# A change to a kernel

A Trainium2 kernel in raw Bass. Each change is traced through the code before it is run; then its result is given, and at the end why.

## The inputs

The reference program's inputs, by name, type and shape:

~~~text
x: float32 [32, 256, 256]
ctx_2048: float32 [32, 77, 512]
g_xattn: float32 [1]
g_ffn: float32 [1]
L0_xattn_w_qkv: float32 [768, 256]
L0_xattn_w_proj: float32 [256, 256]
L0_xattn_b_proj: float32 [256]
L0_ffn_router_gate: float32 [256, 8]
L0_ffn_gate_w: float32 [8, 256, 1024]
L0_ffn_up_w: float32 [8, 256, 1024]
L0_ffn_down_w: float32 [8, 1024, 256]
~~~

## The kernel

This version passes the check below. Parts that the changes do not touch are left out, as marked.

~~~python
import concourse.bass as bass
from concourse import mybir
from contextlib import ExitStack
F32, F16, BF16, I32, U16 = mybir.dt.float32, mybir.dt.float16, mybir.dt.bfloat16, mybir.dt.int32, mybir.dt.uint16
ALU = mybir.AluOpType
ACT = mybir.ActivationFunctionType
AX = mybir.AxisListType.X
B, N, C, NC = 32, 256, 256, 77
H, D = 16, 16
NK = NC + N
T = B * N
E, I, K = 8, 1024, 2
# ... lines 13 to 17 left out
BITS, CUTS = 30, 14
ROW = C + 4
WPIECE = 6 * 512
WS = 64.0
EPS = 1e-5
KP = 336
# ... lines 24 to 36 stand in the diff
    if isinstance(b.n, int):
        return sum(max(0, min(B, b.n + k)) for k in steps)
    return b.n * len(USES) + sum(steps)
class At:
    def __init__(self, n, half, par):
        self.n, self.half, self.par = n, half, par
    def shift(self, k):
        return At(self.n + k, self.half + (self.par + k) // 2, (self.par + k) % 2)
# ... lines 45 to 50 left out
def due(b, h, slot):
    if slot % H != h:
        return None
    n = b.shift(-(slot // H))
    return None if isinstance(n.n, int) and not 0 <= n.n < B else n
def head_due(b, h, lag):
    s = (h - lag) % H
    n = due(b, h, s + lag)
    return n and (n, s)
def place(s):
    return s // 4, s % 4 // 2, s % 2
def settle(eng, waits_over):
    eng.sem_inc(waits_over, 1)
def wait(eng, sem, value):
    if isinstance(value, int) and value <= 0:
        return
    eng.wait_ge(sem, value)
def flamingo_block(nc, x, ctx_kT, ctx, g_xattn, g_ffn, wqkvT, wprojT, b_proj, router_w, gate_w, up_w, down_w, out):
    slots = nc.dram_tensor("slots", [E * REGION + TS, ROW], F32).ap()
    wsplit = nc.dram_tensor("wsplit", [4 * E, 128, WPIECE], F16).ap()
    q_turn = nc.dram_tensor("q_turn", [2, 8, D, 3, 2 * N], F16).ap()
    k_turn = nc.dram_tensor("k_turn", [2, 8, D, 3, 2 * KP], F16).ap()
    max_turn = nc.dram_tensor("max_turn", [2, 4, 2, 2 * N], F16).ap()
    ctx_stack = ExitStack()
    with ctx_stack:
        def sb(name, shape, dt=F32):
            return ctx_stack.enter_context(nc.sbuf_tensor(name, shape, dt))
        def sem(name):
            return ctx_stack.enter_context(nc.semaphore(name))
        bank = [ctx_stack.enter_context(nc.psum_tensor(f"pair{i}", [128, 2, 512], F32)) for i in range(2)]
        self_ps = ctx_stack.enter_context(nc.psum_tensor("self_ps", [128, 512], F32))
        ctx_ps = ctx_stack.enter_context(nc.psum_tensor("ctx_ps", [128, 512], F32))
        o_ps = ctx_stack.enter_context(nc.psum_tensor("o_ps", [128, 512], F32))
        misc = ctx_stack.enter_context(nc.psum_tensor("misc", [128, 512], F32))
        ident = sb("ident", [128, 128])
        tri = sb("tri", [128, 128], F16)
        ones16 = sb("ones16", [128, 128], F16)
# ... lines 88 to 92 left out
        before = sb("before", [128, 8, 8])
        slot_num = sb("slot_num", [128, 2])
        tok_of = sb("tok_of", [128, 2])
        tokTi = sb("tokTi", [128, 512], I32)
# ... lines 97 to 109 stand in the diff
        xr = sb("xr", [128, 2, 2, 256])
        stats = sb("stats", [128, 2, 6])
        mv1 = sb("mv1", [128, 2, 2])
# ... lines 113 to 118 left out
        row = sb("row", [128, 2, 2, ROW])
# ... lines 120 to 132 left out
        sel = sb("sel", [128, 2, 8], F16)
        seen = sb("seen", [128, 8], F16)
# ... lines 135 to 165 left out
        count = sb("count", [128, 1])
# ... lines 167 to 189 left out
        wst = sb("wst", [128, 2, 3, 512])
        wout = sb("wout", [128, 2, 6, 512], F16)
        wb0 = sb("wb0", [128, 4, WPIECE], F16)
        with ExitStack() as att_stack:
            def att(name, shape, dt=F32):
                return att_stack.enter_context(nc.sbuf_tensor(name, shape, dt))
            qst = att("qst", [128, 2, 4, 2, N], F16)
            kst = att("kst", [128, 2, 4, 2, KP], F16)
# ... lines 198 to 222 left out
        s_const = sem("const_loaded")
        s_made = sem("const_made")
        s_pmade = sem("pool_const_made")
        s_tanh = sem("tanh_done")
        sp_waits_over, pool_waits_over, dve_waits_over = sem("sp_waits_over"), sem("pool_waits_over"), sem("dve_waits_over")
# ... lines 228 to 233 left out
        q_saved, k_saved = sem("q_saved"), sem("k_saved")
        q_stacked = [sem("q_stacked0"), sem("q_stacked1")]
        k_stacked = [sem("k_stacked0"), sem("k_stacked1")]
        max_saved = [sem("max_saved0"), sem("max_saved1")]
        max_in = [sem("max_rows_in0"), sem("max_rows_in1")]
        s_w = [sem("w_loaded0"), sem("w_loaded1")]
        s_xr = [sem("residual_loaded0"), sem("residual_loaded1")]
        s_xst = [sem("x1_stored0"), sem("x1_stored1")]
        s_wst = [sem("w_stored0"), sem("w_stored1")]
# ... lines 243 to 249 stand in the diff
            sem("x_split"), sem("q_split"), sem("k_split"), sem("ctx_key_split"), sem("o_split"))
        scored, maxed = sem("scored"), sem("maxed")
        self_scored, ctx_scored, self_exp, ctx_exp = sem("self_scored"), sem("ctx_scored"), sem("self_exp"), sem("ctx_exp")
# ... lines 253 to 267 left out
        def v_view(par, k0, k1, rows=128):
            return va[0:rows, par, k0:k1, 0:H * (D + 1)].rearrange("p k (h d) -> p k h d", h=H)
        def head_rows(hp, n):
            return slice(64 * hp, 64 * hp + n)
# ... lines 272 to 283 left out
            def wait(self):
                self.eng.wait_ge(self.s, self.base + self.n)
            def rest(self):
                self.base, self.n = self.base + self.n, 0
        def batches(eng, body, chain=None):
            def part(n):
# ... lines 290 to 310 left out
        def tiles(eng, body, chain=None):
            def part(*a):
# ... lines 313 to 333 left out
        def _(sp):
# ... lines 335 to 340 left out
            def load_ctx_values(b):
                wait(sp, pv_done, 4 * (b.n - 1))
                sp.dma_start(v_view(b.par, 2, 3, NC)[:, 0, :, 0:D], ctx[bass.ds(b.n, 1), :, C:].rearrange("a k (h d) -> (a k) h d", h=H)
                             ).then_inc(s_cv[b.par], 16)
            def load_weights(b):
                e, q = b.n // 4, b.n % 4
                wait(sp, w_split, 3 * (b.n - 1))
                for k, w in enumerate((gate_w, up_w)):
                    sp.dma_start(wst[:, b.par, k].rearrange("p (k c) -> p k c", k=2),
                                 w[bass.ds(e, 1), :, bass.ds(q * 256, 256)].rearrange("a (k p) c -> p (a k) c", p=128)
                                 ).then_inc(s_w[b.par], 16)
                sp.dma_start(wst[:, b.par, 2].rearrange("p (k c) -> p k c", k=2),
                             down_w[bass.ds(e, 1), bass.ds(q * 256, 256), :].rearrange("a (k p) c -> p (a k) c", p=128)
                             ).then_inc(s_w[b.par], 16)
            def store_weights(b):
                sp.wait_ge(w_split, 3 * (b.n + 1))
                sp.dma_start(wsplit[bass.ds(b.n, 1)].rearrange("q p c -> p (q c)"),
                             wout[:, b.par].rearrange("p s c -> p (s c)")).then_inc(s_wst[b.par], 16)
            def save_q(b):
                to = q_turn[b.par].rearrange("h d m n -> (h d) m n")
                sp.wait_ge(q_split, b.n + 1)
                sp.dma_start(to[:, 0:3:2], qs[:, 0].rearrange("p c n -> p (c n)").unsqueeze(1).to_broadcast([128, 2, 2 * N])
                             ).then_inc(q_saved, 16)
                sp.dma_start(to[:, 1], qs[:, 1].rearrange("p c n -> p (c n)")).then_inc(q_saved, 16)
            def save_k(b):
# ... lines 366 to 368 left out
                settle(sp, sp_waits_over)
                sp.dma_start(to[:, 0:2], ks[:, 0].rearrange("p c n -> p (c n)").unsqueeze(1).to_broadcast([128, 2, 2 * KP])
                             ).then_inc(k_saved, 16)
# ... lines 372 to 378 stand in the diff
                    sp.dma_start(stacks[head_rows(hp, ROWS), b.par].rearrange("p a c n -> p a (c n)"),
                                 turn_[b.par].rearrange("(a h) d m n -> h (d m) a n", h=2)[hp]).then_inc(stacked[b.par], 16)
# ... lines 381 to 383 left out
            def max_rows(b, j):
                sp.wait_ge(max_saved[j % 2], 32 * b.n + 16 * (j // 2) + 16)
                sp.dma_start(qst[MAXROW:MAXROW + 65:64, b.par, j].rearrange("h c n -> h (c n)"), max_turn[b.par, j]).then_inc(max_in[j % 2], 16)
            def load_residual(b):
                wait(sp, s_xst[b.par], 16 * b.half)
                wait(sp, row_ready, b.n - 1)
                sp.dma_start(xr[:, b.par], x[bass.ds(b.n, 1)].rearrange("a (t p) c -> p (a t) c", p=128)).then_inc(s_xr[b.par], 16)
            def store_x1(b):
                sp.wait_ge(emptied, use(b, "proj") + 1)
                sp.dma_start(out[bass.ds(b.n * N, N)].rearrange("(t p) c -> p t c", p=128), xr[:, b.par]).then_inc(s_xst[b.par], 16)
            sp.dma_start(wraw[:], wqkvT.rearrange("(k p) n -> p k n", p=128)).then_inc(s_const, 16)
            for a in range(4):
# ... lines 396 to 423 stand in the diff
                    if n := due(b, h, 5):
# ... lines 425 to 431 stand in the diff
            sp.dma_start(out[T:T + TS].rearrange("(s p) c -> p s c", p=128), padrow[:, :, 0:C]).then_inc(s_dummy, 16)
            sp.dma_start(slots[E * REGION:].rearrange("(s p) c -> p s c", p=128), padrow[:]).then_inc(s_dummy, 16)
# ... lines 434 to 476 left out
        def _(pool):
# ... lines 478 to 485 left out
            chain(pool.memset(ones16[:], 1.0))
            chain(pool.memset(ones32[:], 1.0))
            chain(pool.memset(mhalf[:], -0.5))
            chain(pool.memset(seen[:], 0.0))
            chain(pool.memset(va[:], 1.0))
# ... lines 491 to 496 stand in the diff
            chain(pool.iota(iscr[:, 0:1], [[0, 1]], base=0, channel_multiplier=1))
            chain(pool.iota(iscr[:, 1:9], [[1, 8]], base=0, channel_multiplier=0))
# ... lines 499 to 502 left out
            def scatter(b, c, t):
                if (c, t) == (0, 0):
                    pool.wait_ge(idx_ready, b.n + 1)
                    settle(pool, pool_waits_over)
                pool.indirect_dma_start(out=slots[:], out_offset=bass.IndirectOffsetOnAxis(ap=idx[:, b.par, c, t:t + 1], axis=0),
                                        in_=row[:, b.par, t], in_offset=None).then_inc(s_scat[b.par], 16)
            def split(high, low, src, made, done, count):
                pool.tensor_copy(high, src).then_inc(made, 1)
                pool.wait_ge(made, count)
                pool.tensor_tensor(low, src, high, ALU.subtract).then_inc(done, 1)
            def split_x(b):
                pool.wait_ge(emptied, use(b, "x") + 1)
                if not (isinstance(b.n, int) and b.n == 0):
                    pool.wait_ge(filled, use(b.prev(), "v") + 1)
                settle(pool, pool_waits_over)
                split(xTh[:].rearrange("p k t -> p (k t)"), xTl[:].rearrange("p k t -> p (k t)"), xT[:], x_high, x_split, b.n + 1)
            def split_q(b):
                pool.wait_ge(emptied, use(b, "q") + 1)
                wait(pool, q_saved, 32 * b.n)
                settle(pool, pool_waits_over)
                split(qs[:, 0].rearrange("p c n -> p (c n)"), qs[:, 1].rearrange("p c n -> p (c n)"), qf[:], q_high, q_split, b.n + 1)
            def split_k(b):
# ... lines 525 to 527 left out
                settle(pool, pool_waits_over)
                split(ks[:, 0, :, 0:N], ks[:, 1, :, 0:N], src, k_high, k_split, b.n + 1)
            def split_ctx_k(b):
                pool.wait_ge(s_ck[b.par], 16 * (b.half + 1))
                wait(pool, k_saved, 32 * b.n)
                settle(pool, pool_waits_over)
                split(ks[:, 0, :, N:NK], ks[:, 1, :, N:NK], ckraw[:, b.par], ck_high, ck_split, b.n + 1)
            def split_o(b):
                pool.wait_ge(emptied, use(b, "o") + 1)
                if not (isinstance(b.n, int) and b.n == 0):
# ... lines 538 to 572 stand in the diff
                        if n := due(b, h, SCATTER[k]):
                            scatter(n, k // 2, k % 2)
            batches(pool, body)
# ... lines 576 to 578 left out
            def add_tile(t):
                pool.wait_ge(y_out, t.n + 1)
                wait(pool, s_add, 32 * t.n)
                settle(pool, pool_waits_over)
# ... lines 583 to 591 left out
            add_tile(at(HOLD))
            with pool.Fori(HOLD // 2, (NT - 1) // 2) as i:
                for j in (1, 2):
# ... lines 595 to 601 stand in the diff
                act.wait_ge(filled, use(b, name) + 1)
                src = misc[0:rows, 0:cols]
                last = act.copy(dst, src) if scale is None else act.mul(dst, src, scale)
                last.then_inc(emptied, 1)
            def body(b):
                for h in range(H):
                    if bh := head_due(b, h, 0):
                        n, s = bh
                        g = n.n * H + s
                        act.wait_ge(self_scored, g + 1)
                        wait(act, pv_done, 4 * n.n + s // 4 - 1)
                        act.activation(p[:, s % 8, 0:2].rearrange("p k q -> p (k q)"), self_ps[:], ACT.Exp).then_inc(self_exp, 1)
                    if n := due(b, h, USES["x"] + 1):
                        wait(act, x_split, n.n)
                        take(n, "x", xT[:])
                    if n := due(b, h, USES["q"] + 1):
                        wait(act, q_split, n.n)
                        take(n, "q", qf[:])
                    if n := due(b, h, USES["k"] + 1):
                        wait(act, k_split, n.n)
                        take(n, "k", kf[:])
                    if n := due(b, h, USES["v"] + 1):
                        act.wait_ge(filled, use(n, "v") + 1)
                        wait(act, pv_done, 4 * (n.n - 1))
                        act.copy(v_view(n.par, 0, 2)[:, :, :, 0:D], misc[:].rearrange("p (t h d) -> p t h d", t=2, h=H)).then_inc(emptied, 1)
                    for j in range(4):
                        if n := due(b, h, USES[f"neg{j}"] + 1):
# ... lines 629 to 632 left out
                            take(n, f"neg{j}", negs[:, j % 2], rows=8, cols=128, scale=1.0 / MSCALE)
                    for g, slot in enumerate(OT_SLOT):
                        if n := due(b, h, slot):
                            act.wait_ge(pv_done, 4 * n.n + 2 * g + 2)
                            if g:
                                act.wait_ge(filled, use(n, "back0") + 1)
                            elif not (isinstance(n.n, int) and n.n == 0):
                                act.wait_ge(filled, use(n.prev(), "back1") + 1)
                            act.copy(oTs[:], o_ps[:]).then_inc(ot_out, 1)
                    if n := due(b, h, USES["o"] + 1):
                        wait(act, o_split, n.n)
                        take(n, "o", oT[:])
                    if n := due(b, h, USES["row"] + 1):
                        take(n, "row", xn2T[:].rearrange("p k t -> p (k t)"))
                    if n := due(b, h, USES["router"] + 2):
                        act.wait_ge(emptied, use(n, "router") + 1)
# ... lines 649 to 663 stand in the diff
                act.copy(eTh[:, t.par].rearrange("p k t -> p (k t)"), misc[:]).then_inc(et_hi, 1)
            def high(t, c):
                u = t.n * 8 + c
                act.wait_ge(mult_done, u + 1)
                act.copy(hh[:, c % 4], h32[:, c % 2]).then_inc(hhi_done, 1)
            def tile(t):
# ... lines 670 to 673 left out
                for c in range(8):
                    if not last:
# ... lines 676 to 678 left out
                        act.activation(sg[:, c % 2], bank[c % 4 // 2][:, c % 2, 0:TS], ACT.Silu, scale=1.0 / WS).then_inc(silu_done, 1)
# ... lines 680 to 687 left out
        def _(pe):
            def mm(out_, l, r, start, stop, **kw):
                return pe.matmul(out_, l, r, start=start, stop=stop, **kw)
            def three(dst, lh, ll, rh, rl):
                for n, (l, r) in enumerate(((lh, rh), (ll, rh), (lh, rl))):
                    for k in (0, 1):
                        last = mm(dst, l(k), r(k), n == 0 and k == 0, n == 2 and k == 1)
                return last
            def turn(src, width=128):
                for k in (0, 1):
                    for t in (0, 1):
# ... lines 699 to 728 stand in the diff
            def values(b, a, k):
                last_head = b.n * H + 4 * a + 3
                if k == 0:
                    pe.wait_ge(self_exp, last_head + 1)
                    wait(pe, ot_out, 2 * b.n + a // 2)
# ... lines 734 to 740 stand in the diff
                for j in range(4):
                    at_ = ((j // 2) * 8 + a * 2 + j % 2) * (D + 1)
                    last = mm(o_ps[32 * j:32 * j + 32, (a % 2) * N:(a % 2) * N + N], va[0:n, b.par, k, at_:at_ + 32],
# ... lines 744 to 746 left out
            def step(b, name):
# ... lines 748 to 766 left out
                elif name.startswith("back"):
                    pe.wait_ge(ot_out, 2 * b.n + int(name[4]) + 1)
                    for t in (0, 1):
                        for u in (0, 1):
                            last = pe.transpose(misc[:, (t * 2 + u) * 128:(t * 2 + u) * 128 + 128],
                                                oTs[:, u * N + t * 128:u * N + t * 128 + 128], ident[:])
                elif name == "o":
                    last = turn(lambda t, c: o[:, t, c * 128:c * 128 + 128])
                elif name == "proj":
                    pe.wait_ge(o_split, b.n + 1)
                    for t in (0, 1):
                        dst = misc[:, t * 256:t * 256 + 256]
# ... lines 779 to 786 stand in the diff
                elif name == "router":
                    for t in (0, 1):
                        for c in (0, 1):
                            last = mm(misc[:, t * 8:t * 8 + 8], xn2T[:, c, t * 128:t * 128 + 128], rout[:, c, :], c == 0, c == 1)
                else:
                    pe.wait_ge(sel_ready, b.n + 1)
                    mm(misc[:, 0:8], tri[:], sel[:, 0], True, False)
                    mm(misc[:, 0:8], ones16[:], seen[:], False, True)
                    mm(misc[:, 8:16], tri[:], sel[:, 1], True, False)
                    mm(misc[:, 8:16], ones16[:], seen[:], False, False)
                    last = mm(misc[:, 8:16], ones16[:], sel[:, 0], False, True)
                last.then_inc(filled, 1)
            pe.wait_ge(s_made, 1)
# ... lines 800 to 809 stand in the diff
                                values(n, a, k)
                    for name, slot in USES.items():
                        if n := due(b, h, slot):
# ... lines 813 to 819 left out
            mm(misc[:, 0:8], ones16[:], seen[:], True, True).then_inc(s_cnt, 1)
# ... lines 821 to 824 left out
            def search(u):
                if u <= BITS + CUTS:
                    pe.wait_ge(s_cnt_in, u + 2)
                    mm(self_ps[:, 0:1], same_expert[:], count[:], True, True).then_inc(s_count, 1)
                elif u == BITS + CUTS + 1:
                    pe.wait_ge(s_limin, 1)
                    mm(self_ps[:, 8:24], ones32[0:8, :], diag[:].rearrange("p a e -> p (a e)"), True, True).then_inc(s_lim, 1)
            def turn_tile(t):
                pe.wait_ge(s_xe[t.par], 16 * (t.half + 1))
                wait(pe, et_lo, t.n)
                turn(lambda s, c: xe[:, t.par, s, c * 128:c * 128 + 128]).then_inc(et_filled, 1)
            def weights(t, part, low, c, k=0):
# ... lines 837 to 851 left out
            def down(t, c):
# ... lines 853 to 857 left out
                for s in (0, 1):
                    rows = slice(s * 128, s * 128 + 128)
                    dst = y_ps[t.par][:, s * 256:s * 256 + 256]
# ... lines 861 to 865 left out
            def tile(t):
# ... lines 867 to 873 left out
                for c in range(8):
                    if not last:
                        if c == 0:
                            pe.wait_ge(et_lo, t.n + 1)
                            pe.wait_ge(s_wl[t.par], 16 * (t.half + 1))
# ... lines 879 to 891 left out
        def _(dve):
# ... lines 893 to 904 left out
            link(dve.tensor_copy(tnum[:], iscr[:, 16:16 + NT + 1]))
            link(dve.tensor_scalar(iscr[:, 256:384], iscr[:, 128:256], 7, None, ALU.bitwise_and))
# ... lines 907 to 919 stand in the diff
            def norm_stats(step, src, mv, ve, ready):
                if step == 0:
                    for t in (0, 1):
                        settle(dve, dve_waits_over)
# ... lines 924 to 926 left out
                settle(dve, dve_waits_over)
# ... lines 928 to 932 left out
            def row_max(b, s):
                g = b.n * H + s
                a, c, hp = place(s)
                at_ = a * 8 + hp * 4 + c * 2
                dve.wait_ge(scored, g + 1)
                dve.tensor_reduce(negall[:, at_:at_ + 2], bank[s % 2][:, :, 0:NK], AX, ALU.max, negate=True).then_inc(maxed, 1)
            def o_evac(b, g, step):
# ... lines 940 to 945 left out
                dst = o[:, :, g * 128:g * 128 + 128].rearrange("p t (v d) -> p t v d", d=16)
# ... lines 947 to 950 left out
            def route(b, step):
                par = b.par
                link.wait()
                if step == 0:
                    dve.tensor_tensor(lg[:], logits, bc(lmax[:], 2, [128, 2, 8]), ALU.subtract).then_inc(emptied, 1)
# ... lines 956 to 982 left out
                elif step == 11:
                    link.note(dve.scalar_tensor_tensor(den[:], pg[:, 0], 1e-9, pg[:, 1], ALU.add, ALU.add))
                    link.note(dve.tensor_reduce(row[:, par, :, C + 3:C + 4].rearrange("p t a -> p (t a)"), ohe[:], AX, ALU.add))
                    link.note(dve.tensor_copy(row[:, par, :, C], tok_of[:]))
                elif step == 12:
                    link.note(dve.reciprocal(den[:], den[:]))
                    link.note(dve.tensor_scalar(tok_of[:], tok_of[:], float(N), None, ALU.add))
                elif step == 13:
                    link.note(dve.tensor_tensor(row[:, par, :, C + 1:C + 3].rearrange("p t c -> p c t"), pg[:],
                                                bc(den[:], 1, [128, 2, 2]), ALU.mult))
                    link.note(dve.tensor_tensor(gall[:, bass.ds(2 * b.n, 2)], ohs[:], bc(den[:], 2, [128, 2, 8]), ALU.mult))
                elif step == 14:
                    dve.wait_ge(filled, use(b, "count") + 1)
                    dve.tensor_tensor(pos[:], logits, bc(region_at[:], 1, [128, 2, 8]), ALU.add).then_inc(emptied, 1)
                    link.note(dve.tensor_tensor(seen[:], seen[:], sel[:, 0], ALU.add))
                elif step == 15:
                    dve.wait_ge(emptied, use(b, "count") + 1)
                    link.note(dve.tensor_tensor(seen[:], seen[:], sel[:, 1], ALU.add))
                    for c in (0, 1):
                        link.note(dve.tensor_tensor(ohq[:, c], oh[:, c], pos[:], ALU.mult))
                elif step == 16:
# ... lines 1004 to 1019 stand in the diff
                    last.then_inc(xn_ready, 1)
# ... lines 1021 to 1043 stand in the diff
                    if quarter == part and (n := due(b, h, slot)):
                        for step in steps:
                            route(n, step)
            def body(b):
                for h in range(H):
                    for quarter in range(4):
                        between(b, h, quarter)
                        if quarter == 0 and (bs := head_due(b, h, M_LAG)):
                            row_max(*bs)
# ... lines 1053 to 1068 left out
            link(dve.tensor_tensor(tbase[:], tnum[:], tbase[:], ALU.subtract))
# ... lines 1070 to 1087 left out
            def counted(compare, src, limit):
                dve.tensor_scalar(gcmp[:], src, limit, 0.0, compare, ALU.add, accum_out=count[:]).then_inc(s_cnt_in, 1)
            def search(u, part):
# ... lines 1091 to 1132 left out
                elif (u, part) in ((BITS + CUTS + 2, 2), (BITS + CUTS + 3, 2)):
                    dst = (thr_t, cut_t)[u - BITS - CUTS - 2]
                    link.note(dve.tensor_reduce(dst[:], tcmp2[:], AX, ALU.add))
            def turned_low(t):
                dve.wait_ge(et_hi, t.n + 1)
                dve.tensor_tensor(eTl[:, t.par].rearrange("p k t -> p (k t)"), misc[:], eTh[:, t.par].rearrange("p k t -> p (k t)"),
                                  ALU.subtract).then_inc(et_lo, 1)
            def low_h(t, c):
                dve.wait_ge(hhi_done, t.n * 8 + c + 1)
                dve.tensor_tensor(hl[:, c % 4], h32[:, c % 2], hh[:, c % 4], ALU.subtract).then_inc(hlo_done, 1)
# ... lines 1143 to 1200 left out
            def tile(t):
# ... lines 1202 to 1207 left out
                for c in range(8):
                    if not last:
# ... lines 1210 to 1212 left out
                        dve.tensor_tensor(h32[:, c % 2], sg[:, c % 2], bank[c % 4 // 2][:, c % 2, TS:2 * TS], ALU.mult).then_inc(mult_done, 1)
# ... lines 1214 to 1266 left out
~~~

## The check

Each version is built for the chip and then run in the instruction-level simulator with its race detector on. The run must end, and the outputs must be finite and agree with the reference within bounds. A version can fail by a data race, a semaphore race, a deadlock, NaN or inf, wrong values, a read of memory that it has not written, or a refusal by the build. The simulator fills memory that was never written with NaN and refuses most reads of bytes that still belong to an earlier tile.

## Change 1, to the kernel above

~~~diff
--- before.py
+++ after.py
@@ -24,13 +24,13 @@
 ROWS = 3 * D
 MAXROW = ROWS
 MSCALE = 64.0
-USES = {"x": -28, "q": -24, "k": -21, "v": -14, "neg0": -7, "neg1": -3, "neg2": 1, "neg3": 5,
-        "back0": 12, "back1": 19, "o": 22, "proj": 26, "row": 32, "router": 39, "count": 47}
-S_LAG, M_LAG, T_LAG = -12, -11, -1
-V_SLOT, OT_SLOT = (4, 8, 12, 16), (11, 19)
+USES = {"x": -30, "q": -25, "k": -22, "v": -15, "neg0": -8, "neg1": -4, "neg2": 0, "neg3": 4,
+        "back0": 11, "back1": 19, "o": 22, "proj": 25, "row": 30, "router": 37, "count": 45}
+S_LAG, M_LAG, T_LAG = -13, -12, -2
+V_SLOT, OT_SLOT = (3, 7, 11, 15), (11, 19)
 VROW = H * (D + 1) + D
-W_SCALE, W_HIGH, W_LOW = (0, 2, 3), (7, 8, 13), (10, 12, 14)
-SCATTER = (51, 53, 55, 57)
+W_HIGH, W_LOW = (3, 6, 9), (4, 7, 10)
+SCATTER = (49, 51, 53, 55)
 def use(b, name):
     t = USES[name]
     steps = [-((o - t) // 16) for o in USES.values()]
@@ -97,13 +97,13 @@
         mhalf = sb("mhalf", [128, 2])
         wraw = sb("wraw", [128, 2, 768])
         praw = sb("praw", [128, 2, 256])
-        braw = sb("braw", [1, 256])
+        braw = sb("braw", [33, 256])
         rout = sb("rout", [128, 2, 8])
         wq = sb("wq", [128, 2, 2, 256], F16)
         wk = sb("wk", [128, 2, 2, 256], F16)
         wv = sb("wv", [128, 2, 2, 256], F16)
         wp = sb("wp", [128, 2, 2, 256], F16)
-        bp = sb("bp", [1, 2, 256], F16)
+        bp = sb("bp", [128, 256], F16)
         tgx = sb("tgx", [128, 1])
         tgf = sb("tgf", [128, 1])
         xb = sb("xb", [128, 2, 2, 256])
@@ -243,7 +243,7 @@
         s_scat = [sem("rows_scattered0"), sem("rows_scattered1")]
         ve1_ready, rs1_ready, ve2_ready, rs2_ready = sem("ve1_ready"), sem("rs1_ready"), sem("ve2_ready"), sem("rs2_ready")
         xn_ready, row_ready = sem("xn_ready"), sem("row_ready")
-        w_scaled, w_high, w_split = sem("w_scaled"), sem("w_high"), sem("w_split")
+        w_high, w_split = sem("w_high"), sem("w_split")
         filled, emptied = sem("misc_filled"), sem("misc_emptied")
         x_high, q_high, k_high, ck_high, o_high = sem("x_high"), sem("q_high"), sem("k_high"), sem("ctx_key_high"), sem("o_high")
         x_split, q_split, k_split, ck_split, o_split = (
@@ -372,7 +372,7 @@
                 sp.dma_start(to[:, 2], ks[:, 1].rearrange("p c n -> p (c n)")).then_inc(k_saved, 16)
             def stack(b, stacks, turn_, saved, stacked):
                 wait(sp, self_scored, H * (b.n - 1))
-                wait(sp, ctx_scored, H * (b.n - 1))
+                wait(sp, ctx_scored, H // 2 * (b.n - 1))
                 settle(sp, sp_waits_over)
                 sp.wait_ge(saved, 32 * (b.n + 1))
                 for hp in (0, 1):
@@ -396,28 +396,29 @@
                 for c in (0, 1):
                     r = (a % 2) * 64 + c * 32
                     sp.dma_start(praw[r:r + 32, a // 2], wprojT[c * 128 + a * 32:c * 128 + a * 32 + 32]).then_inc(s_const, 16)
-            sp.dma_start(braw[:], b_proj.rearrange("(a n) -> a n", a=1)).then_inc(s_const, 16)
+            for r in (0, 32):
+                sp.dma_start(braw[r:r + 1], b_proj.rearrange("(a n) -> a n", a=1)).then_inc(s_const, 16)
             sp.dma_start(rout[:], router_w.rearrange("(k p) n -> p k n", p=128)).then_inc(s_const, 16)
             sp.dma_start(tgx[:], g_xattn.rearrange("(a n) -> a n", a=1).to_broadcast([128, 1])).then_inc(s_const, 16)
             sp.dma_start(tgf[:], g_ffn.rearrange("(a n) -> a n", a=1).to_broadcast([128, 1])).then_inc(s_const, 16)
             def body(b):
                 for h in range(H):
                     for j in range(4):
-                        if n := due(b, h, 4 * j - 3):
+                        if n := due(b, h, 4 * j - 4):
                             max_rows(n, j)
-                        if n := due(b, h, 4 * j - 5):
+                        if n := due(b, h, 4 * j - 6):
                             save_max(n, j)
-                    if n := due(b, h, -38):
+                    if n := due(b, h, -40):
                         load_x(n)
-                    if n := due(b, h, -21):
+                    if n := due(b, h, -22):
                         save_q(n)
-                    if n := due(b, h, -19):
+                    if n := due(b, h, -20):
                         save_k(n)
+                    if n := due(b, h, -18):
+                        stack(n, qst, q_turn, q_saved, q_stacked)
                     if n := due(b, h, -17):
-                        stack(n, qst, q_turn, q_saved, q_stacked)
-                    if n := due(b, h, -16):
                         stack(n, kst, k_turn, k_saved, k_stacked)
-                    if n := due(b, h, -14):
+                    if n := due(b, h, -15):
                         load_ctx_values(n)
                     if n := due(b, h, -6):
                         load_weights(n)
@@ -425,7 +426,7 @@
                         load_residual(n)
                     if n := due(b, h, 16):
                         store_weights(n)
-                    if n := due(b, h, 28):
+                    if n := due(b, h, 27):
                         store_x1(n)
             batches(sp, body)
             sp.wait_ge(s_padrow, 1)
@@ -491,6 +492,7 @@
             for hp in (0, 1):
                 chain(pool.memset(kst[64 * hp + 32:64 * hp + 64], MSCALE))
             chain(pool.memset(ks[:], 0.0))
+            chain(pool.memset(bp[:], 0.0))
             chain(pool.memset(before[:], 1.0))
             chain(pool.affine_select(out=before[:], in_=before[:], compare_op=ALU.is_gt, fill=0.0, base=0,
                                      pattern=[[1, 8], [-1, 8]], channel_multiplier=0))
@@ -538,35 +540,28 @@
                     pool.wait_ge(filled, use(b.prev(), "proj") + 1)
                 settle(pool, pool_waits_over)
                 split(oTh[:].rearrange("p k t -> p (k t)"), oTl[:].rearrange("p k t -> p (k t)"), oT[:], o_high, o_split, b.n + 1)
-            def scale_weights(b, n):
-                if n == 0:
-                    pool.wait_ge(s_w[b.par], 48 * (b.half + 1))
-                    settle(pool, pool_waits_over)
-                pool.tensor_scalar(wst[:, b.par, n], wst[:, b.par, n], WS, None, ALU.mult).then_inc(w_scaled, 1)
             def low_weights(b, n):
                 pool.wait_ge(w_high, 3 * b.n + n + 1)
-                pool.tensor_tensor(wout[:, b.par, 3 + n], wst[:, b.par, n], wout[:, b.par, n], ALU.subtract).then_inc(w_split, 1)
+                pool.scalar_tensor_tensor(wout[:, b.par, 3 + n], wst[:, b.par, n], WS, wout[:, b.par, n], ALU.mult, ALU.subtract).then_inc(w_split, 1)
             def body(b):
                 for h in range(H):
-                    if n := due(b, h, -31):
+                    if n := due(b, h, -33):
                         pool.wait_ge(ve1_ready, n.n + 1)
                         pool.tensor_tensor(rs1[:], ve1[:], mhalf[:], ALU.pow).then_inc(rs1_ready, 1)
-                    if n := due(b, h, 28):
+                    if n := due(b, h, 27):
                         pool.wait_ge(ve2_ready, n.n + 1)
                         pool.tensor_tensor(rs2[:], ve2[:], mhalf[:], ALU.pow).then_inc(rs2_ready, 1)
+                    if n := due(b, h, -29):
+                        split_x(n)
                     if n := due(b, h, -27):
-                        split_x(n)
-                    if n := due(b, h, -25):
                         split_ctx_k(n)
-                    if n := due(b, h, -23):
+                    if n := due(b, h, -24):
                         split_q(n)
-                    if n := due(b, h, -20):
+                    if n := due(b, h, -21):
                         split_k(n)
                     if n := due(b, h, USES["o"] + 1):
                         split_o(n)
                     for k in range(3):
-                        if n := due(b, h, W_SCALE[k]):
-                            scale_weights(n, k)
                         if n := due(b, h, W_LOW[k]):
                             low_weights(n, k)
                     for k in range(4):
@@ -595,7 +590,7 @@
                     add_tile(At(2 * i + j, i + j // 2, j % 2))
         @block.scalar
         def _(act):
-            act.wait_ge(s_const, 208)
+            act.wait_ge(s_const, 224)
             act.activation(tgx[:], tgx[:], ACT.Tanh).then_inc(s_tanh, 1)
             act.activation(tgf[:], tgf[:], ACT.Tanh).then_inc(s_tanh, 1)
             def take(b, name, dst, rows=128, cols=512, scale=None):
@@ -649,15 +644,14 @@
                         act.activation(ex[:], lg[:], ACT.Exp).then_inc(ex_ready, 1)
                     for k in range(3):
                         if n := due(b, h, W_HIGH[k]):
-                            act.wait_ge(w_scaled, 3 * n.n + k + 1)
                             if k == 0:
+                                act.wait_ge(s_w[n.par], 48 * (n.half + 1))
                                 wait(act, s_wst[n.par], 16 * n.half)
-                            act.copy(wout[:, n.par, k], wst[:, n.par, k]).then_inc(w_high, 1)
-                    if bh := head_due(b, h, 0):
+                            act.mul(wout[:, n.par, k], wst[:, n.par, k], WS).then_inc(w_high, 1)
+                    if (bh := head_due(b, h, 0)) and h % 2:
                         n, s = bh
-                        g = n.n * H + s
-                        act.wait_ge(ctx_scored, g + 1)
-                        act.activation(p[0:NC, s % 8, 2], ctx_ps[0:NC, 0:N], ACT.Exp).then_inc(ctx_exp, 1)
+                        act.wait_ge(ctx_scored, n.n * H // 2 + s // 2 + 1)
+                        act.activation(p[0:NC, s % 8 - 1:s % 8 + 1, 2], ctx_ps[0:NC].rearrange("p (h q) -> p h q", h=2), ACT.Exp).then_inc(ctx_exp, 1)
             batches(act, body)
             def turned_high(t):
                 act.wait_ge(et_filled, t.n + 1)
@@ -699,30 +693,37 @@
                         last = pe.transpose(misc[:, k * 256 + t * 128:k * 256 + t * 128 + 128],
                                             src(t, k), ident[:])
                 return last
-            def scores(b, s):
+            def score_half(b, s, t):
                 g = b.n * H + s
                 a, c, hp = place(s)
                 rows = head_rows(hp, ROWS)
-                wait(pe, maxed, g - 1)
-                if s == 0:
-                    pe.wait_ge(q_stacked[b.par], 32 * (b.half + 1))
-                    pe.wait_ge(k_stacked[b.par], 32 * (b.half + 1))
-                for t in (0, 1):
-                    last = mm(bank[s % 2][:, t, 0:NK], qst[rows, b.par, a, c, t * 128:t * 128 + 128],
-                              kst[rows, b.par, a, c, 0:NK], True, True)
-                last.then_inc(scored, 1)
-            def turned_scores(b, s):
-                g = b.n * H + s
+                if t == 0:
+                    wait(pe, maxed, g - 1)
+                    if s == 0:
+                        pe.wait_ge(q_stacked[b.par], 32 * (b.half + 1))
+                        pe.wait_ge(k_stacked[b.par], 32 * (b.half + 1))
+                last = mm(bank[s % 2][:, t, 0:NK], qst[rows, b.par, a, c, t * 128:t * 128 + 128],
+                          kst[rows, b.par, a, c, 0:NK], True, True)
+                if t == 1:
+                    last.then_inc(scored, 1)
+            def turned_self(b, s, k):
                 a, c, hp = place(s)
                 rows = head_rows(hp, ROWS + 1)
-                if s % 4 == 0:
-                    pe.wait_ge(max_in[a % 2], 32 * b.n + 16 * (a // 2) + 16)
-                wait(pe, self_exp, g)
-                for k in (0, 1):
-                    last = mm(self_ps[:, k * N:k * N + N], kst[rows, b.par, a, c, k * 128:k * 128 + 128], qst[rows, b.par, a, c], True, True)
-                last.then_inc(self_scored, 1)
-                wait(pe, ctx_exp, g)
-                mm(ctx_ps[0:NC, 0:N], kst[rows, b.par, a, c, N:NK], qst[rows, b.par, a, c], True, True).then_inc(ctx_scored, 1)
+                if k == 0:
+                    if s % 4 == 0:
+                        pe.wait_ge(max_in[a % 2], 32 * b.n + 16 * (a // 2) + 16)
+                    wait(pe, self_exp, b.n * H + s)
+                last = mm(self_ps[:, k * N:k * N + N], kst[rows, b.par, a, c, k * 128:k * 128 + 128], qst[rows, b.par, a, c], True, True)
+                if k == 1:
+                    last.then_inc(self_scored, 1)
+            def turned_ctx(b, s):
+                a, c, hp = place(s)
+                rows = head_rows(hp, ROWS + 1)
+                if s % 2 == 0:
+                    wait(pe, ctx_exp, b.n * H // 2 + s // 2)
+                last = mm(ctx_ps[0:NC, s % 2 * N:s % 2 * N + N], kst[rows, b.par, a, c, N:NK], qst[rows, b.par, a, c], True, True)
+                if s % 2:
+                    last.then_inc(ctx_scored, 1)
             def turn_max(b, j):
                 pe.wait_ge(maxed, b.n * H + 4 * j + 4)
                 mm(misc[0:8, 0:128], negall[:, 8 * j:8 * j + 8], ident[:], True, True).then_inc(filled, 1)
@@ -734,7 +735,7 @@
                     if a == 0:
                         pe.wait_ge(emptied, use(b, "v") + 1)
                 if k == 2:
-                    pe.wait_ge(ctx_exp, last_head + 1)
+                    pe.wait_ge(ctx_exp, b.n * H // 2 + 2 * a + 2)
                     if a == 0:
                         pe.wait_ge(s_cv[b.par], 16 * (b.half + 1))
                 n = 128 if k < 2 else NC
@@ -779,8 +780,7 @@
                         for n, (l, s) in enumerate(((oTh, 0), (oTl, 0), (oTh, 1))):
                             for c in (0, 1):
                                 mm(dst, l[:, c, t * 128:t * 128 + 128], wp[:, s, c, :], n == 0 and c == 0, False)
-                        mm(dst, ones16[0:1, :], bp[:, 0, :], False, False)
-                        last = mm(dst, ones16[0:1, :], bp[:, 1, :], False, True)
+                        last = mm(dst, ones16[:], bp[:], False, True)
                 elif name == "row":
                     pe.wait_ge(row_ready, b.n + 1)
                     last = turn(lambda t, c: row[:, b.par, t, c * 128:c * 128 + 128])
@@ -800,10 +800,15 @@
             pe.wait_ge(s_pmade, 2)
             def body(b):
                 for h in range(H):
-                    if bs := head_due(b, h, S_LAG):
-                        scores(*bs)
-                    if bs := head_due(b, h, T_LAG):
-                        turned_scores(*bs)
+                    if (bs := head_due(b, h, 0)) and h % 2 == 0:
+                        turned_ctx(bs[0], bs[1])
+                    for k in (0, 1):
+                        if bs := head_due(b, h, S_LAG):
+                            score_half(*bs, k)
+                        if bs := head_due(b, h, T_LAG):
+                            turned_self(*bs, k)
+                    if (bs := head_due(b, h, 0)) and h % 2 == 0:
+                        turned_ctx(bs[0], bs[1] + 1)
                     for a, slot in enumerate(V_SLOT):
                         for k in range(3):
                             if n := due(b, h, slot + k):
@@ -907,13 +912,14 @@
             link(dve.tensor_scalar(same_expert[:], iscr[:, 256:384], 0.0, None, ALU.is_equal))
             link(dve.tensor_scalar(region_at[:], iota8[:], float(REGION), None, ALU.mult))
             dve.tensor_scalar(padrow[:, :, C], slot_num[:], float(T), None, ALU.add).then_inc(s_padrow, 1)
-            dve.wait_ge(s_const, 208)
+            dve.wait_ge(s_const, 224)
             link(dve.tensor_scalar(wraw[:, :, 0:256], wraw[:, :, 0:256], D ** -0.5, None, ALU.mult))
             for w, src in ((wq, wraw[:, :, 0:256]), (wk, wraw[:, :, 256:512]), (wv, wraw[:, :, 512:768]), (wp, praw[:])):
                 link(dve.tensor_copy(w[:, 0], src))
                 link(dve.tensor_tensor(w[:, 1], src, w[:, 0], ALU.subtract))
-            link(dve.tensor_copy(bp[:, 0], braw[:]))
-            dve.tensor_tensor(bp[:, 1], braw[:], bp[:, 0], ALU.subtract).then_inc(s_made, 1)
+            for r in (0, 32):
+                link(dve.tensor_copy(bp[r:r + 1], braw[r:r + 1]))
+            dve.tensor_tensor(bp[32:33], braw[32:33], bp[32:33], ALU.subtract).then_inc(s_made, 1)
             dve.wait_ge(s_tanh, 2)
             link(dve.tensor_scalar(bitf[:], tgf[:], 1.0 / (WS * WS), None, ALU.mult))
             link(dve.tensor_copy(tgf[:], bitf[:]))
@@ -1004,16 +1010,16 @@
                     link.note(dve.tensor_reduce(idxf[:], ohq[:], AX, ALU.add))
                 else:
                     dve.tensor_copy(idx[:, par], idxf[:]).then_inc(idx_ready, 1)
-            ROUTE = {(40, 2): (0,), (41, 2): (1,), (41, 3): (2,), (42, 0): (3,), (42, 1): (4,), (42, 2): (5,), (42, 3): (6, 7),
-                     (43, 0): (8,), (43, 1): (9,), (43, 2): (10,), (43, 3): (11,), (44, 0): (12,), (44, 1): (13,),
-                     (48, 3): (14,), (49, 0): (15,), (49, 1): (16,), (49, 2): (17,)}
+            ROUTE = {(38, 2): (0,), (39, 2): (1,), (39, 3): (2,), (40, 0): (3,), (40, 1): (4,), (40, 2): (5,), (40, 3): (6, 7),
+                     (41, 0): (8,), (41, 1): (9,), (41, 2): (10,), (41, 3): (11,), (42, 0): (12,), (42, 1): (13,),
+                     (46, 3): (14,), (47, 0): (15,), (47, 1): (16,), (47, 2): (17,)}
             def between(b, h, quarter):
-                for step, (slot, part) in enumerate(((-32, 0), (-32, 2), (-32, 3))):
+                for step, (slot, part) in enumerate(((-34, 0), (-34, 2), (-34, 3))):
                     if quarter == part and (n := due(b, h, slot)):
                         if step == 0:
                             dve.wait_ge(s_x[n.par], 16 * (n.half + 1))
                         norm_stats(step, xb[:, n.par], mv1, ve1, ve1_ready)
-                if quarter == 2 and (n := due(b, h, -30)):
+                if quarter == 2 and (n := due(b, h, -32)):
                     dve.wait_ge(rs1_ready, n.n + 1)
                     for t in (0, 1):
                         last = dve.tensor_scalar(xn[:, t], xb[:, n.par, t], mv1[:, t, 0:1], rs1[:, t:t + 1], ALU.subtract, ALU.mult)
@@ -1021,23 +1027,23 @@
                 for g, slot in enumerate((USES["back0"] + 1, USES["back1"] + 1)):
                     if quarter < 2 and (n := due(b, h, slot)):
                         o_evac(n, g, quarter)
-                if quarter == 0 and (n := due(b, h, 27)):
+                if quarter == 0 and (n := due(b, h, USES["proj"] + 1)):
                     dve.wait_ge(filled, use(n, "proj") + 1)
                     dve.wait_ge(s_xr[n.par], 16 * (n.half + 1))
                     xrow = xr[:, n.par].rearrange("p t c -> p (t c)")
                     dve.scalar_tensor_tensor(xrow, misc[:], tgx[:, 0:1], xrow, ALU.mult, ALU.add).then_inc(emptied, 1)
-                for step, (slot, part) in enumerate(((27, 2), (28, 0), (28, 2))):
+                for step, (slot, part) in enumerate(((26, 2), (27, 0), (27, 2))):
                     if quarter == part and (n := due(b, h, slot)):
                         if step == 0:
                             dve.wait_ge(emptied, use(n, "proj") + 1)
                         norm_stats(step, xr[:, n.par], mv2, ve2, ve2_ready)
-                if quarter == 2 and (n := due(b, h, 29)):
+                if quarter == 2 and (n := due(b, h, 28)):
                     dve.wait_ge(rs2_ready, n.n + 1)
                     wait(dve, s_scat[n.par], 64 * n.half)
                     for t in (0, 1):
                         last = dve.tensor_scalar(row[:, n.par, t, 0:C], xr[:, n.par, t], mv2[:, t, 0:1], rs2[:, t:t + 1], ALU.subtract, ALU.mult)
                     last.then_inc(row_ready, 1)
-                if quarter == 0 and (n := due(b, h, 40)):
+                if quarter == 0 and (n := due(b, h, USES["router"] + 1)):
                     dve.wait_ge(filled, use(n, "router") + 1)
                     link.note(dve.tensor_reduce(lmax[:], logits, AX, ALU.max))
                 for (slot, part), steps in ROUTE.items():
~~~

### Trace

1. Hunks, in order.
- Constants: `USES`, the three lags, `V_SLOT`, `W_HIGH`, `W_LOW` and `SCATTER` move; `W_SCALE` goes.
- `braw` becomes [33,256] and `bp` [128,256] F16.
- `w_scaled` goes.
- `stack` waits for `ctx_scored` at 8 per batch.
- SP loads `braw` twice, on partitions 0 and 32; its slots shift.
- Pool clears `bp`; `scale_weights` goes; `low_weights` becomes a `scalar_tensor_tensor`; its slots shift.
- ACT waits for `s_const` 224, scales with `act.mul`, and takes the context exp once per head pair into `p[0:NC, s % 8 - 1:s % 8 + 1, 2]`.
- PE splits scores into `score_half`, `turned_self` and `turned_ctx`; `ctx_ps` holds two heads; `values` waits for a pair count; the bias is one matmul.
- DVE builds `bp`; `ROUTE` and the norm slots shift.

2. Constant count. `wraw` is 1 DMA, `praw` 4 × 2 = 8, `braw` now 2, `rout`, `tgx` and `tgf` 3: 14 × 16 = 224. Both printed waits say 224.

3. Bias. Does `ones16[:] @ bp[:]` read unwritten bytes? `chain(pool.memset(bp[:], 0.0))` covers all 128 rows, and DVE then writes rows 0 and 32. The product sums the partitions, so it gives high + low in every row. Only rows 0 and 32 of `braw` are read, and both are loaded. The low part has `braw[32:33]` and `bp[32:33]`, both starting in quadrant 1, so the Trainium skill's two-quadrant hazard does not arise.

4. Is the Pool memset ordered before DVE's row copies? DVE's `tensor_copy(tnum[:], iscr[...])` stands earlier and reads the iota results. Those iotas come after the memset in the same `chain`. The DVE wait itself lies in left-out lines; the printed order places `bp` ahead of data DVE already needs. PE waits for `s_made` and `s_pmade`.

5. Weights. Old: scale in place, copy to F16, subtract. New: `act.mul(wout[:, n.par, k], wst[:, n.par, k], WS)`, then (wst × 64) − high. The factor 64 is exact in fp32, so the values agree. All operands of the Pool instruction are in SBUF, with [128,512] shapes.

6. Who orders the load before Pool's read? ACT waits for `s_w[n.par]` at 48·(half+1) when k = 0, and `w_high` follows; Pool waits for `w_high`. For n = 2, half = 1: 96, six DMAs of 16. Reload of `wst[par]` for b waits for `w_split` 3(b−1), which covers the Pool reads of b−2, each of which follows ACT's. `wout` reuse: ACT waits for `s_wst` 16·half at k = 0, and Pool's low part follows `w_high`. Slots 3/4, 6/7, 9/10 precede the store at 16. Closed.

7. Misc slots modulo 16: x 2, q 7, k 10, v 1, neg 8, 12, 0, 4, back 11 and 3, o 6, proj 9, row 14, router 5, count 13. All are distinct, so `use` orders them without ties. Prologue depth: −40 and −38 both floor to −3 batches, and 55 and 57 both to 3, so a depth in batches need not grow.

8. Self scores, h = 5. PE computes head 7 (`T_LAG` −2) and waits `self_exp` ≥ g = 7, so heads 0 to 6 are exponentiated. Head 6 is ACT's first act in slot 6. Can this cycle? ACT must finish slot 5, whose takes use PE slot 4. Its context exp of pair (4,5) needs PE slot 4's matmul of head 5; the latest ACT work that slot 4 waited for is the exp of head 5, at the start of ACT slot 5. No cycle.

9. Context pairs, h = 4: `turned_ctx` of head 4 waits `ctx_exp` ≥ 2, meaning pairs (0,1) and (2,3), the latter at the end of ACT slot 3. That needs PE slot 2. Head 5 follows in slot 4, then `ctx_scored` is 3, and ACT slot 5 waits for 0 + 5//2 + 1 = 3. `values(b, 0, 2)` at slot 5 waits `ctx_exp` ≥ 2: pairs 0 and 1, from ACT slot 3. For a = 3, slot 17, the wait is 8, and pair 7 comes in slot 15. Closed.

10. `p` reuse. The pair exp at s = 5 writes entries 4 and 5. ACT's self exp of s = 4 waited `pv_done` 4n, which covers the previous batch's a = 3 heads in those entries; that value arrives at slot 17, relative slot 1. The out view is [77,2,256], the same as the rearranged `ctx_ps`. Closed.

11. Second start in `ctx_ps`. Each head is one complete group; `first_mm` clears bits, not data, as the Trainium skill's PSUM page says. Columns 0:256 keep their data. ACT reads only after the odd head's increment.

12. Row tiles. Head s even sits on partitions 0 to 48, odd on 64 to 112, so both row tiles write one bank. The skill's PSUM page warns that different row tiles must not write one bank at once. In a middle slot four matmuls lie between, and two self matmuls on the even tile must follow the first context matmul. In the last batch at h = 14, `head_due(b, 14, -2)` gives batch 32, so None, and scores are None too: heads 14 and 15 of `ctx_ps` are then issued back to back with no wait. On silicon this is a hazard. Whether the check models concurrent row tiles is not shown; the columns are disjoint, the engine is the same, and its matmuls start and complete in order. A possible conflict, not a certain one.

13. Scores and max: head g is scored at slot s−13, maxed at s−12; neg j at 4j−8 needs head 4j+3, maxed at 4j−9. `save_max` 4j−6, `max_rows` 4j−4, self of head 4j at 4j−2. Kept in order.

14. `stack`: for b = 2 the waits are `self_scored` 16 and `ctx_scored` 8, all of batch 0. SP issues it at slot 14 of batch 0; pair (14,15) ends PE slot 14. Does PE slot 14 need later SP work? Its self head 0 of batch 1 needs `max_rows` j = 0 from slot 12. Scores of b = 2 begin at slot −13, after the stacks at −18 and −17. No cycle.

15. Remaining chains. x: stats −34, `rs1` −33, `xn` −32, x −30, split −29, q −25. q: split −24, save −22; k −22: split −21, save −20. proj 25: evacuated 26, `rs2` 27, row at 28 and PE 30. router 37: lmax 38, exp 39. sel by 42, count 45, evacuation (46,3), idx (47,2), scatter 49. PE row in slot 14 waits for DVE's count evacuation in the same slot, which needs only PE slot 13. o_ps: `values` a = 2 at 11 waits for `ot_out` from ACT slot 11, itself needing PE slot 9.

16. Symbolic waits: `b.n * H // 2` uses floor division on the loop value, as `load_weights` already does with `b.n // 4`. Later batches give 8n, exact.

17. Weighing: counts, slots, values and reuse all close. The riskiest new access is the paired write of `ctx_ps`; its data hazards close with `wait(pe, ctx_exp, ...)` and the increment under `if s % 2`, leaving the row-tile overlap in the final slot as the residual doubt, a PSUM bank conflict if modelled. The forecast is a pass.

Verdict before the run: it passes the check (chance of passing: 76 in 100).

### Result

The version was refused by the build.

~~~text
ValueError: I-1156: Engine Pool is invalid for TensorScalarPtr instruction. Must be DVE. A scalar_tensor_tensor runs only on the Vector engine (DVE), and the compiler refuses the program. Use nc.vector.scalar_tensor_tensor
  line 294, in batches: part(n)
  line 292, in part: body(at(n))
  line 566, in body: low_weights(n, k)
  line 545, in low_weights: pool.scalar_tensor_tensor(wout[:, b.par, 3 + n], wst[:, b.par, n], WS, wout[:, b.par, n], ALU.mult, ALU.subtract).then_inc(w_split, 1)
~~~

## Trying a fix

The message says that `scalar_tensor_tensor` is legal only on the Vector engine. Its frames lead through `body` to `low_weights(n, k)`, whose Pool line computes wst × WS − high. The change set this off: it removed Pool's `tensor_scalar` scaling and folded the factor into the subtraction. Step 5 checked the value and the shapes, but not the engine. A repair that keeps the change's fusion has to form the same difference without a separate scaling pass. Moving `low_weights` to DVE does that; a scale on Pool followed by a subtract would bring back the removed instruction and semaphore. DVE keeps the wait for `w_high`, which follows ACT's waits for `s_w` and `s_wst`, and keeps the increment of `w_split` that both SP waits read. No other printed Pool line uses this instruction; the other printed uses are already on DVE.

~~~diff
--- before.py
+++ after.py
@@ -541,7 +541,4 @@
                 settle(pool, pool_waits_over)
                 split(oTh[:].rearrange("p k t -> p (k t)"), oTl[:].rearrange("p k t -> p (k t)"), oT[:], o_high, o_split, b.n + 1)
-            def low_weights(b, n):
-                pool.wait_ge(w_high, 3 * b.n + n + 1)
-                pool.scalar_tensor_tensor(wout[:, b.par, 3 + n], wst[:, b.par, n], WS, wout[:, b.par, n], ALU.mult, ALU.subtract).then_inc(w_split, 1)
             def body(b):
                 for h in range(H):
@@ -562,7 +559,4 @@
                     if n := due(b, h, USES["o"] + 1):
                         split_o(n)
-                    for k in range(3):
-                        if n := due(b, h, W_LOW[k]):
-                            low_weights(n, k)
                     for k in range(4):
                         if n := due(b, h, SCATTER[k]):
@@ -1014,4 +1008,7 @@
                      (41, 0): (8,), (41, 1): (9,), (41, 2): (10,), (41, 3): (11,), (42, 0): (12,), (42, 1): (13,),
                      (46, 3): (14,), (47, 0): (15,), (47, 1): (16,), (47, 2): (17,)}
+            def low_weights(b, n):
+                dve.wait_ge(w_high, 3 * b.n + n + 1)
+                dve.scalar_tensor_tensor(wout[:, b.par, 3 + n], wst[:, b.par, n], WS, wout[:, b.par, n], ALU.mult, ALU.subtract).then_inc(w_split, 1)
             def between(b, h, quarter):
                 for step, (slot, part) in enumerate(((-34, 0), (-34, 2), (-34, 3))):
@@ -1047,4 +1044,7 @@
                     dve.wait_ge(filled, use(n, "router") + 1)
                     link.note(dve.tensor_reduce(lmax[:], logits, AX, ALU.max))
+                for k in range(3):
+                    if quarter == 3 and (n := due(b, h, W_LOW[k])):
+                        low_weights(n, k)
                 for (slot, part), steps in ROUTE.items():
                     if quarter == part and (n := due(b, h, slot)):
~~~

The instruction now stands on the engine that the message requires, with both SBUF inputs starting at partition 0. DVE waits at the end of slots 4, 7 and 10 for ACT's copies of slots 3, 6 and 9, which need only earlier DVE work, so no cycle appears. All nine-slot handshakes with SP keep their counts. Residual risks are faults the refusal hid: the shared `ctx_ps` bank, the `bp` memset ordering that rests on left-out lines, and the shifted slots. A pass is more likely than not. Chance of passing: 70 in 100.

The patched version failed with a data race.

~~~text
PsumBankConflict: PSUM bank conflict (core 0): PE WRITE(ctx_ps) and the earlier PE WRITE(ctx_ps) both use PSUM bank 5, partitions 0-31, and nothing orders them: the earlier instruction is PE instruction #101 and engine PE is only synchronized with PE instructions through #100. PSUM collision: two Tensor Engine matmuls from different row tiles (stationary operands at SBUF partitions 0 and 64, tiling mode 64x128) write the same PSUM bank quadrant (partitions 0-76 and 0-76) without ordering. The PE array runs different row tiles of one tiling mode concurrently; on trn2 this is NRT error 1004 (PSUM_COLLISION) at 4 or more fp32 columns per matmul and silently wrong sums at 1-2 columns. Order the two with a semaphore wait, or put them on different banks. (neuron-cc's scheduler fences such pairs, in a pass concourse does not run; Tile serializes the accesses to each PSUM bank.)
[cut]
~~~

### A second try, on top of the first

The refusal is gone; the conflict it hid now shows, at the place step 12 doubted. The message is cut after its advice. It names two PE writes of `ctx_ps`, with stationary operands at SBUF partitions 0 and 64: the even and the odd head of a pair in `turned_ctx`. PE is synchronised only through instruction 100, while the earlier write is 101. The new `if s % 2 == 0` limits the `ctx_exp` wait to the even head, so the odd head's matmul into columns 256 to 511 of the same bank waits for nothing. The self matmuls between them are no completion wait, so this is not confined to the last slots. A repair can make the odd write wait for the even one. A count of its own keeps the pair counts of `ctx_scored` intact. `self_ps` waits per head, and each `bank[s % 2]` keeps one row tile.

~~~diff
--- before.py
+++ after.py
@@ -250,4 +250,5 @@
             sem("x_split"), sem("q_split"), sem("k_split"), sem("ctx_key_split"), sem("o_split"))
         scored, maxed = sem("scored"), sem("maxed")
+        ctx_even = sem("ctx_even")
         self_scored, ctx_scored, self_exp, ctx_exp = sem("self_scored"), sem("ctx_scored"), sem("self_exp"), sem("ctx_exp")
         pv_done, ot_out = sem("pv_done"), sem("turned_out_copied")
@@ -716,7 +717,11 @@
                 if s % 2 == 0:
                     wait(pe, ctx_exp, b.n * H // 2 + s // 2)
+                else:
+                    pe.wait_ge(ctx_even, b.n * H // 2 + s // 2 + 1)
                 last = mm(ctx_ps[0:NC, s % 2 * N:s % 2 * N + N], kst[rows, b.par, a, c, N:NK], qst[rows, b.par, a, c], True, True)
                 if s % 2:
                     last.then_inc(ctx_scored, 1)
+                else:
+                    last.then_inc(ctx_even, 1)
             def turn_max(b, j):
                 pe.wait_ge(maxed, b.n * H + 4 * j + 4)
~~~

Each even head adds one to `ctx_even`, and its odd partner waits for 8 per batch plus s // 2 + 1, which is exactly that increment. It comes from an earlier PE matmul, so the wait cannot close a cycle, and the next increment follows the wait on the same engine. The next pair is held by `ctx_exp`. One more semaphore is taken. Faults further on, such as the shifted slots or the `bp` constants, may still show, but a pass is likelier. Chance of passing: 80 in 100.

The patched version passed the check.

The pass confirms the two patches together; the first alone failed with the bank conflict, the second was not run without the first, and the patched version was not run on a chip. The last patch cures the bank conflict by making the odd head wait for the even one's completion. It gives up overlap of that pair on PE, and DVE takes over Pool's subtraction. The first try's "All nine-slot handshakes with SP" is false: two printed SP waits use `w_split`, and their counts are unchanged.

## Why change 1 failed

The rule comes from the build's message: a `scalar_tensor_tensor` is accepted only on DVE. Before the change Pool scaled with `tensor_scalar` and subtracted with `tensor_tensor`, two instructions that the passing kernel issues there.

The refusal hid a second fault. Matmuls from different row tiles of one tiling mode that write one PSUM bank quadrant need a wait or an explicit drain between them, whatever their columns; queue order on PE is not enough. Before the change each context matmul was preceded by `wait(pe, ctx_exp, g)`, which ordered it behind the previous head's.

On a chip. The build refuses this version, so no program exists and nothing reaches a chip.

The trace in hindsight. Step 5 went wrong. It closed on "All operands of the Pool instruction are in SBUF, with [128,512] shapes", which checks memory and shape but never asks whether Pool accepts the instruction. The printed code gave a warning: outside the constant set-up, every printed compute call on `pool` is `tensor_copy`, `tensor_tensor` or `tensor_scalar`, while `scalar_tensor_tensor` appears only under `dve`. That pattern does not prove the rule, but it made the new engine and instruction pairing the place to doubt.

Step 12 raised the paired `ctx_ps` writes as a row-tile conflict and left them open, resting partly on in-order matmul completion and on the four matmuls that lie between in a middle slot. The Trainium skill's PSUM page leaves synchronization of different row tiles in one bank to software, so neither closes the doubt. The second run settled it: the check does model the conflict. Step 17 named the right access as the riskiest, yet still forecast a pass. It also wrongly confined the missing order to the final slot: in a middle slot none of the matmuls between the pair waits for the even head's completion either. The patched version puts a wait for `ctx_even` before each odd head's matmul. Steps 8, 9 and 14 keep their conclusions, since that wait needs only an earlier PE matmul.

To carry over. When a change fuses two operations into one instruction, check that the engine it is issued on accepts that instruction, apart from operand memory and shape. When a change lets two matmuls write the same PSUM bank quadrant, compare their row tiles and tiling modes: different row tiles of one tiling mode need a wait or an explicit drain between them, even on the same engine and with disjoint columns.
